# Filler matmuls added to the tensor-engine program of the first two pipeline steps

A Trainium2 kernel in raw Bass, reviewed for correctness before it was run.

## The reference

~~~python
import numpy as np
import jax
import jax.numpy as jnp
def _softmax(x, axis=-1):
    return jax.nn.softmax(x, axis=axis)
def _gelu(x):
    return jax.nn.gelu(x, approximate=True)
def _silu(x):
    return jax.nn.silu(x)
def _sigmoid(x):
    return jax.nn.sigmoid(x)
def _layernorm(x, axis=-1, eps=1e-05):
    m = jnp.mean(x, axis=axis, keepdims=True)
    v = jnp.var(x, axis=axis, keepdims=True)
    return (x - m) / jnp.sqrt(v + eps)
def _scatter_add(tgt, idx, src, axis=0):
    return tgt.at[idx].add(src)
def _segment_sum(src, seg, n):
    return jax.ops.segment_sum(src, seg, n)
kernel_name = 'mk_vit_tower_cls_d1_tok_img1024_r4_43019d'
def setup_inputs(seed: int=0):
    np.random.seed(seed)
    _w = jnp.asarray
    def _rec_inputs():
        import jax
        import jax.numpy as jnp
        _rk = jax.random.key(seed)
        x = -0.00016672 + 0.999947 * jax.random.normal(jax.random.fold_in(_rk, 1), (64, 3, 224, 224), jnp.float32)
        cls_tok = 0.02 * jax.random.normal(jax.random.fold_in(_rk, 5), (1, 1, 256), jnp.float32)
        return (x, cls_tok)
    x, cls_tok = _rec_inputs()
    def _L0_tok_setup():
        import jax, jax.numpy as jnp
        import numpy as np
        P = 16
        DIM = 256
        CH = 3
        H = W_IMG = 96
        BATCH = 64
        PATCH_DIM = CH * P * P
        def positional_embedding(dim):
            d = dim // 2
            w = jnp.power(10000.0 * jnp.ones(d, dtype=jnp.float32), 2.0 * jnp.arange(d, dtype=jnp.float32) / d)
            sin = jnp.sin(w)
            cos = jnp.cos(w)
            return jnp.stack([sin, cos], axis=1).reshape(-1)
        key = jax.random.key(seed)
        k1, k2, k3 = jax.random.split(key, 3)
        x = jax.random.normal(k1, (BATCH, CH, H, W_IMG), dtype=jnp.float32)
        W = jax.random.normal(k2, (DIM, PATCH_DIM), dtype=jnp.float32) * (1.0 / np.sqrt(PATCH_DIM))
        b = jax.random.normal(k3, (DIM,), dtype=jnp.float32) * 0.02
        return {'x': x, 'W': W, 'b': b}
    _L0_tok_all = _L0_tok_setup()
    _L0_tok_in = {k: v for k, v in _L0_tok_all.items() if k in ('W', 'b')}
    del _L0_tok_all
    def _L0_attn_setup():
        import jax, jax.numpy as jnp
        import numpy as np
        NUM_HEADS = 16
        def _stablemax3_s(x):
            pos = 1.0 + x * (1.0 + 0.5 * x * (1.0 + x / 3.0))
            neg = 1.0 / (1.0 - x * (1.0 - 0.5 * x * (1.0 - x / 3.0)))
            return jnp.where(x >= 0, pos, neg)
        def stablemax3(logits, axis=-1):
            logits = logits - jnp.max(logits, axis=axis, keepdims=True)
            s = _stablemax3_s(logits)
            return s / jnp.sum(s, axis=axis, keepdims=True)
        key = jax.random.key(seed)
        k1, k2, k3 = jax.random.split(key, 3)
        B, S, D = (2, 512, 256)
        x = jax.random.normal(k1, (B, S, D), dtype=jnp.float32)
        w_qkv = jax.random.normal(k2, (3 * D, D), dtype=jnp.float32) * 0.02
        w_out = jax.random.normal(k3, (D, D), dtype=jnp.float32) * 0.02
        b_out = jnp.zeros((D,), dtype=jnp.float32)
        return {'x': x, 'w_qkv': w_qkv, 'w_out': w_out, 'b_out': b_out}
    _L0_attn_all = _L0_attn_setup()
    _L0_attn_in = {k: v for k, v in _L0_attn_all.items() if k in ('w_qkv', 'w_out', 'b_out')}
    del _L0_attn_all
    def _L0_ffn_setup():
        import jax, jax.numpy as jnp
        import numpy as np
        B, S, D, F, E = (4, 512, 256, 1024, 4)
        key = jax.random.key(seed)
        ks = jax.random.split(key, 8)
        sd = 1.0 / np.sqrt(D)
        sf = 1.0 / np.sqrt(F)
        return {'x': jax.random.normal(ks[0], (B, S, D), dtype=jnp.float32), 'W1': jax.random.uniform(ks[1], (E, D, F), jnp.float32, -sd, sd), 'b1': jax.random.uniform(ks[2], (E, F), jnp.float32, -sd, sd), 'W2': jax.random.uniform(ks[3], (E, F, D), jnp.float32, -sf, sf), 'b2': jax.random.uniform(ks[4], (E, D), jnp.float32, -sf, sf), 'Wu': jax.random.uniform(ks[5], (D, 1), jnp.float32, -sd, sd), 'bu': jax.random.uniform(ks[6], (1,), jnp.float32, -sd, sd)}
    _L0_ffn_all = _L0_ffn_setup()
    _L0_ffn_in = {k: v for k, v in _L0_ffn_all.items() if k in ('W1', 'b1', 'W2', 'b2', 'Wu', 'bu')}
    del _L0_ffn_all
    return {'x': x, 'cls_tok': cls_tok, 'L0_tok_W': _L0_tok_in['W'], 'L0_tok_b': _L0_tok_in['b'], 'L0_attn_w_qkv': _L0_attn_in['w_qkv'], 'L0_attn_w_out': _L0_attn_in['w_out'], 'L0_attn_b_out': _L0_attn_in['b_out'], 'L0_ffn_W1': _L0_ffn_in['W1'], 'L0_ffn_b1': _L0_ffn_in['b1'], 'L0_ffn_W2': _L0_ffn_in['W2'], 'L0_ffn_b2': _L0_ffn_in['b2'], 'L0_ffn_Wu': _L0_ffn_in['Wu'], 'L0_ffn_bu': _L0_ffn_in['bu']}
def reference(x, cls_tok, L0_tok_W, L0_tok_b, L0_attn_w_qkv, L0_attn_w_out, L0_attn_b_out, L0_ffn_W1, L0_ffn_b1, L0_ffn_W2, L0_ffn_b2, L0_ffn_Wu, L0_ffn_bu):
    import jax
    import jax.numpy as jnp
    def _L0_tok_ref(x, W, b):
        import jax, jax.numpy as jnp
        import numpy as np
        P = 16
        DIM = 256
        CH = 3
        H = W_IMG = 96
        BATCH = 64
        PATCH_DIM = CH * P * P
        def positional_embedding(dim):
            d = dim // 2
            w = jnp.power(10000.0 * jnp.ones(d, dtype=jnp.float32), 2.0 * jnp.arange(d, dtype=jnp.float32) / d)
            sin = jnp.sin(w)
            cos = jnp.cos(w)
            return jnp.stack([sin, cos], axis=1).reshape(-1)
        n, c, h_full, w_full = x.shape
        h, w = (h_full // P, w_full // P)
        patches = x.reshape(n, c, h, P, w, P)
        patches = patches.transpose(0, 2, 4, 3, 5, 1)
        patches = patches.reshape(n, h * w, P * P * c)
        y = jnp.einsum('npd,ed->npe', patches, W) + b
        pos = positional_embedding(DIM)
        return y + pos
    def _L0_attn_ref(x, w_qkv, w_out, b_out):
        import jax, jax.numpy as jnp
        import numpy as np
        NUM_HEADS = 16
        def _stablemax3_s(x):
            pos = 1.0 + x * (1.0 + 0.5 * x * (1.0 + x / 3.0))
            neg = 1.0 / (1.0 - x * (1.0 - 0.5 * x * (1.0 - x / 3.0)))
            return jnp.where(x >= 0, pos, neg)
        def stablemax3(logits, axis=-1):
            logits = logits - jnp.max(logits, axis=axis, keepdims=True)
            s = _stablemax3_s(logits)
            return s / jnp.sum(s, axis=axis, keepdims=True)
        B, S, D = x.shape
        H = NUM_HEADS
        hd = D // H
        scale = hd ** (-0.5)
        qkv = x @ w_qkv.T
        qkv = qkv.reshape(B, S, 3, H, hd)
        qkv = jnp.transpose(qkv, (2, 0, 3, 1, 4))
        q, k, v = (qkv[0], qkv[1], qkv[2])
        attn = jnp.einsum('bhsd,bhtd->bhst', q, k) * scale
        attn = stablemax3(attn, axis=-1)
        out = jnp.einsum('bhst,bhtd->bhsd', attn, v)
        out = jnp.transpose(out, (0, 2, 1, 3)).reshape(B, S, D)
        return out @ w_out.T + b_out
    def _L0_ffn_ref(x, W1, b1, W2, b2, Wu, bu):
        import jax, jax.numpy as jnp
        import numpy as np
        B, S, D, F, E = (4, 512, 256, 1024, 4)
        n_exp = W1.shape[0]
        seq = x.shape[1]
        u = jax.nn.sigmoid(jnp.einsum('bsd,do->bso', x, Wu) + bu)[..., 0]
        k = jnp.clip(jnp.ceil(u * n_exp), 1, n_exp).astype(jnp.int32)
        h = jax.nn.relu(jnp.einsum('bsd,edf->bsef', x, W1) + b1)
        y = jnp.einsum('bsef,efd->bsed', h, W2) + b2
        s_idx = jnp.arange(seq)
        out = jnp.zeros_like(x)
        for i in range(1, n_exp + 1):
            e_idx = (s_idx + i - 1) % n_exp
            y_i = jnp.take_along_axis(y, e_idx[None, :, None, None], axis=2)[:, :, 0, :]
            w = jnp.where(k >= i, u / i, 0.0)
            out = out + w[..., None] * y_i
        return out
    h = _L0_tok_ref(x, L0_tok_W, L0_tok_b)
    h = jnp.concatenate([jnp.broadcast_to(cls_tok, (h.shape[0], 1, h.shape[2])), h], axis=1)
    h = h + _L0_attn_ref(_layernorm(h, axis=-1), L0_attn_w_qkv, L0_attn_w_out, L0_attn_b_out)
    h = h + _L0_ffn_ref(_layernorm(h, axis=-1), L0_ffn_W1, L0_ffn_b1, L0_ffn_W2, L0_ffn_b2, L0_ffn_Wu, L0_ffn_bu)
    return h
_drawn_inputs = setup_inputs
def setup_inputs(seed=0):
    import zlib
    import numpy as np
    out = dict(_drawn_inputs(seed))
    spreads = {'L0_attn_b_out': (0.0, 0.1)}
    factors = {'cls_tok': 30.098, 'L0_tok_b': 3.385, 'L0_ffn_b1': 8.0, 'L0_ffn_b2': 6.837}
    for name, (base, spread) in spreads.items():
        noise = np.random.default_rng([zlib.crc32(name.encode()), seed]).standard_normal(out[name].shape)
        drawn = base * np.exp(spread * noise) if base else spread * noise
        out[name] = jnp.asarray(drawn.astype(out[name].dtype))
    for name, factor in factors.items():
        out[name] = (out[name] * factor).astype(out[name].dtype)
    return out
~~~

## The kernel before

This version passed the check below.

Parts that the change does not touch are left out, as marked.

~~~python
from contextlib import ExitStack
import concourse.bass as bass
from concourse import mybir
F32 = mybir.dt.float32
ACT = mybir.ActivationFunctionType
ALU = mybir.AluOpType
AX = mybir.AxisListType
P = 128
EPS = 1e-5
LN3 = 1.0986122886681098
def vit_block(nc, xT, cls_tok, w_tok, b_tok, pos, w_qk, w_v, w_o, b_o, w1, b1, w2, b2, wu, bu,
              ident_in, head_mask_in, class_mask_in, out):
    B, _, KT, SP_ = xT.shape
    D = w_tok.shape[2]
    DK = D // P
    H, HD = 16, D // 16
    S = SP_ - 1
    HB = SP_ // 2
    E, _, _, F = w1.shape
    FB = F // P
    PAIRS = B // 2
    N = 2 * S
    NPAD = N + 2
    NB = -(-N // 32)
    NROW = NB * 32
    GP = 200
    UNITS = E * FB
    rows_of = (HB, S - HB)
    LAST = PAIRS - 1
    RING, RING2, RINGT = 6, 8, 5
    with ExitStack() as ctx:
        def sb(name, shape):
            return ctx.enter_context(nc.sbuf_tensor(name, shape, F32))
        def sem(name):
            return ctx.enter_context(nc.semaphore(name))
# ... lines 36 to 83 left out
        w1_sums = nc.dram_tensor("w1_sums", (E, FB // 2, P, 4, P), F32, kind="Internal").ap()
        w2_sums = nc.dram_tensor("w2_sums", (E, 4, P, FB // 2 * P), F32, kind="Internal").ap()
        ps = ctx.enter_context(nc.psum_tensor("ps", [P, 8, 512], F32))
        U0, U1, Y0, Y1 = 4, 5, 6, 7
        HOMES = (dict(embed0=U0, embed1=U1, mean=Y0, var=Y1, q00=U0, k00=Y0, q10=U1, k10=Y1, q01=U0, k01=Y0, q11=U1, k11=Y1, v0=U0, v1=U1,
# ... lines 89 to 93 left out
        SPARE = 400
        LOW_HOMES = ((U0, 0, U0, 0, U0, U0, U0, U0), (0,) * 8, (0,) * 8)
        HK = KT // 2
# ... lines 97 to 243 left out
        COUPLES = FB // 2
        STEP = E * COUPLES
        PRODUCTS = 7
# ... lines 247 to 251 left out
        PLACES = {2: ((0, 0, 4),), 3: ((1, 0, 4),), 4: ((2, 0, 4),), 5: ((3, 0, 4),), 6: ((4, 0, 4),), 7: ((5, 0, 3),),
# ... lines 253 to 259 left out
        CONSTS = 5
        LATE = 4 + E
        POOL_CONSTS = 9
        PREP = 4
        STORES = 4 * (DK + 1)
        LAST_STORES = 4 * DK * 2
        FINAL = PAIRS * E - 1
# ... lines 267 to 1166 left out
        def _(pe):
# ... lines 1168 to 1175 left out
                old, w = c - 1, w1s[:, (c - 1) % 2]
                wait(pe, upv_kept, c)
                if ends:
                    pe.wait_ge(wz_in[old % 2], 32 * (old // 2 + 1))
                    ins = add_product(up_first(old), w[:, 5], xt13[:, old // STEP % 2, 1])
                if begins:
                    pe.wait_ge(xn2_ready, c // STEP + 1)
                    pe.wait_ge(zb_ready, 1)
                    pe.wait_ge(wx_in[c % 2], 32 * (c // 2 + 1))
                    ins = add_product(up_first(c), w1s[:, c % 2, 0], tokens(c, 0, 0), start=True)
                ins.then_inc(up_first_done, 1)
                if ends:
                    wait(pe, u1_ready, old)
                    pe.wait_ge(xt_ready, at(old // STEP, 4, 4))
                    add_product(up_second[:, S:N], w[:, 4], xt13[:, old // STEP % 2, 0], start=True)
                    add_product(up_second[:, 0:S], w[:, 3], xt4[:]).then_inc(up_second_done, 1)
            def up_half_2(c, ends, begins):
                old, w = c - 1, w1s[:, (c - 1) % 2]
                if begins:
                    pe.wait_ge(xt_ready, at(c // STEP, 4, 3))
                    wait(pe, upx_kept, c)
                    pe.wait_ge(up1_kept, c + 1)
                    add_product(up_first(c), w1s[:, c % 2, 1], tokens(c, 0, 1)).then_inc(up_first_done, 1)
                if ends:
                    pe.wait_ge(u2_ready, c)
                    add_product(up_second[:, S:N], w[:, 6], tokens(old, 1, 1))
                    add_product(up_second[:, 0:S], w[:, 2], tokens(old, 1, 0), start=True).then_inc(up_second_done, 1)
            def product(x, k, g_from, g_to):
                first, last = x * COUPLES, x * COUPLES + COUPLES - 1
                if (x, k, g_from) == (0, 0, 0):
                    pe.wait_ge(q_max_ready, at(1, 4, 4))
                if (k, g_from) == (0, 0):
                    wait(pe, d1_ready, x)
                    pe.wait_ge(r1_ready, last)
                if (k, g_from) == (1, 0):
                    pe.wait_ge(t_ready, 4 * last - 1)
                    pe.wait_ge(down1_kept, x + 1)
                if (k, g_from) == (2, 0):
                    pe.wait_ge(downv_kept, x + 1)
                if (k, g_from) == (3, 0):
                    pe.wait_ge(downx_kept, x + 1)
                if (k, g_from) == (4, 0):
                    pe.wait_ge(t_ready, 4 * last + 4)
                if (k, g_from) == (5, 0):
                    pe.wait_ge(d2_ready, x + 1)
                if k in (0, 6, 4) and g_from == 0:
                    pe.wait_ge(wa_in[(0, 6, 4).index(k)], 16 * (x + 1))
                if k in (3, 1, 2, 5) and g_from == 0:
                    pe.wait_ge(ws_in[(3, 1, 2, 5).index(k)], 16 * (x + 1))
                place = down_both[:, S:N] if k in (3, 5) else down_both[:, 0:S]
                for g in range(g_from, g_to):
                    c = first + g
                    s = w_s[:, :, g]
                    if (k, c) == (0, last):
                        pe.wait_ge(r1_ready, last + 1)
                    if (k, c) == (1, last):
                        pe.wait_ge(t_ready, 4 * last + 3)
                    lhs = (w_a[:, 0, g], s[:, 1], s[:, 2], s[:, 0], w_a[:, 2, g], s[:, 3], w_a[:, 1, g])[k]
                    rhs = (hidden(c)[:, 0:S], hidden(c)[:, S:N], hidden_t(c, 1), hidden_t(c, 0), hidden_t(c, 2), hidden2(c)[:, S:N], hidden2(c)[:, 0:S])[k]
                    ins = add_product(place, lhs, rhs, start=g == 0 and k in (0, 3, 6))
                if g_to == COUPLES:
                    ins.then_inc(prod_done, 1)
            def gap(b, k, *free):
                img, o, half = block_of(b, k)
                pe.wait_ge(k_ready, at(b, 4, 2 * img + 2))
                pe.wait_ge(q_max_ready, at(b, 4, 2 * img + 2))
                for w in free:
                    pe.wait_ge(*w)
                for j in range(2):
                    for r in range(4):
                        ins = mm(ps[0:HB, r, j * S:(j + 1) * S], k_one[32 * r:32 * r + 32, o, j, img * S + half * HB:img * S + (half + 1) * HB],
                                 q_max[32 * r:32 * r + 32, o, j, img * S:(img + 1) * S], start=True, stop=True)
                ins.then_inc(gap_done, 1)
            def lowest(f, k, *free):
                img, o, half = block_of(f, k)
                rows = rows_of[half]
                pe.wait_ge(q_ready, at(f, 4, 2 * img + o + 1))
                pe.wait_ge(k_ready, at(f, 4, 2 * img + o + 1))
                for w in free:
                    pe.wait_ge(*w)
                first = img * S + half * HB
                for j in range(2):
                    for r in range(4):
                        ins = mm(low_block(f, k)[0:rows, r, j * S:(j + 1) * S], q_max[32 * r:32 * r + 32, o, j, first:first + rows],
                                 k_one[32 * r:32 * r + 32, o, j, img * S:(img + 1) * S], start=True, stop=True)
                ins.then_inc(low_done, 1)
            def weigh(b, a, *free):
                img, o = a // 2, a % 2
                wait(pe, whole_ready, at(b, 8, 2 * a))
                pe.wait_ge(probs_ready, at(b, 8, 2 * a + 2))
                pe.wait_ge(v_ready, at(b, 2, img + 1))
                for w in free:
                    pe.wait_ge(*w)
                for c in range(2):
                    for half in range(2):
                        for r in range(4):
                            ins = mm(weighed(b, a)[32 * r:32 * r + 32, c * S:(c + 1) * S], v[0:rows_of[half], img, half, 8 * o + 2 * r + c, :],
                                     probs[0:rows_of[half], (2 * a + half) % 4, 2 * r + 1 - c, :], start=half == 0, stop=half == 1)
                ins.then_inc(av_done, 1)
            def keep_busy(count):
                for _ in range(count):
                    mm(ps[:, 3, SPARE:SPARE + 112], mean_w[:], mean_w[:, 0:112], start=True, stop=True)
            def embed_first():
                pe.wait_ge(pool_const, 1)
                keep_busy(8)
                for kk in range(KT):
                    pe.wait_ge(first_in[kk], 32)
                    for m in range(DK):
                        ins = mm(bank(f"embed{m}", 0)[:, 0:2 * (S - 1)], wtok[:, kk, m * P:(m + 1) * P], x[:, :, kk, 1:S], start=kk == 0, stop=kk == KT - 1)
                        if kk == KT - 1:
                            ins.then_inc(emb_done, 1)
            def embed(f, m, *free):
                pe.wait_ge(x_in, at(f, 16, 0))
                for w in free:
                    pe.wait_ge(*w)
                for kk in range(KT):
                    ins = mm(bank(f"embed{m}", f)[:, 0:2 * (S - 1)], wtok[:, kk, m * P:(m + 1) * P], pixels(f)[:, :, kk, 1:S], start=kk == 0, stop=kk == KT - 1)
                ins.then_inc(emb_done, 1)
            def embed_product(f, k, *free):
                if k == 0:
                    pe.wait_ge(es_ready, 4)
                    pe.wait_ge(pt_ready, at(f - 2, 4, 4))
                if k == 1:
                    pe.wait_ge(emb1_kept, f - 1)
                if k == 2:
                    pe.wait_ge(embv_kept, f - 1)
                if k == 3:
                    pe.wait_ge(embx_kept, f - 1)
                if k == 5:
                    pe.wait_ge(h_ready, at(f, 2, 1))
                for w in free:
                    pe.wait_ge(*w)
                place = emb_both[:, S - 1:2 * (S - 1)] if k in (3, 5) else emb_both[:, 0:S - 1]
                for kk in range(HK):
                    a11, a12, a22 = wtok[:, kk, 0:P], wtok[:, HK + kk, 0:P], wtok[:, HK + kk, P:2 * P]
                    s1, s2, s3, s4 = (wtok_s[:, i, kk] for i in range(4))
                    b11, b21, t2, b22 = (x[:, a, i * HK + kk, 1:S] for a in range(2) for i in range(2))
                    t1, t3, t4 = (pix_t[:, i, kk, 1:S] for i in range(3))
                    lhs, rhs = ((a11, b11), (s2, t2), (s3, t3), (s1, t1), (a22, t4), (s4, b22), (a12, b21))[k]
                    ins = add_product(place, lhs, rhs, start=kk == 0 and k in (0, 3, 6))
                if k not in (3, 5):
                    ins.then_inc(emb7_done, 1)
            def mean(f, *free):
                pe.wait_ge(hs_ready, at(f, 1, 1))
                for w in free:
                    pe.wait_ge(*w)
                mm(bank("mean", f)[:, 0:N], mean_w[:], sums_of(f)[:, 0], start=True, stop=True).then_inc(mean_done, 1)
            def variance(f, *free):
                pe.wait_ge(sqs_ready, at(f, 1, 1))
                for w in free:
                    pe.wait_ge(*w)
                mm(bank("var", f)[:, 0:N], mean_w[:], sums_of(f)[:, 0], start=True, stop=True).then_inc(var_done, 1)
            def mean2(b, *free):
                pe.wait_ge(hs2_ready, at(b, 1, 1))
                for w in free:
                    pe.wait_ge(*w)
                mm(bank("mean2", b)[:, 0:N], mean_w[:], xn2[:, b % 2, 0, :], start=True, stop=True).then_inc(mean2_done, 1)
            def variance2(b, *free):
                pe.wait_ge(sqs2_ready, at(b, 1, 1))
                for w in free:
                    pe.wait_ge(*w)
                mm(bank("var2", b)[:, 0:N], mean_w[:], xn2[:, b % 2, 0, :], start=True, stop=True).then_inc(var2_done, 1)
            def gate_logit(b, *free):
                pe.wait_ge(zs_ready, at(b, 1, 1))
                for w in free:
                    pe.wait_ge(*w)
                mm(bank("z", b)[:, 0:N], ones[:], hc[:, 0, :], start=True, stop=True).then_inc(z_done, 1)
            def project(f, name, o, img, *free):
                pe.wait_ge(xn_ready, at(f, 1, 1))
                pe.wait_ge(w_in, 16 * 3)
                for w in free:
                    pe.wait_ge(*w)
                column = (name == "k") * D + o * P
                for kk in range(DK):
                    ins = mm(bank(f"{name}{o}{img}", f)[:, 0:S], wqk[:, kk, column:column + P], xn[:, kk, img * S:(img + 1) * S], start=kk == 0, stop=kk == DK - 1)
                ins.then_inc(q_done if name == "q" else k_done, 1)
            def project_v(f, img, *free):
                for w in free:
                    pe.wait_ge(*w)
                for half in range(2):
                    first = img * S + half * HB
                    for kk in range(DK):
                        ins = mm(bank(f"v{img}", f)[0:HB, half * D:(half + 1) * D], xn[:, kk, first:first + HB], wv[:, kk, :], start=kk == 0, stop=kk == DK - 1)
                ins.then_inc(v_done, 1)
            def project_out(b, m, *free):
                pe.wait_ge(att_ready, at(b, 4, 4))
                for w in free:
                    pe.wait_ge(*w)
                for kk in range(DK):
                    ins = mm(bank(f"out{m}", b)[:, 0:N], wo[:, kk, m * P:(m + 1) * P], att[:, kk, :], start=kk == 0, stop=kk == DK - 1)
                ins.then_inc(out_done, 1)
            def lows_to_columns(f, img, *free):
                for w in free:
                    pe.wait_ge(*w)
                for half in range(2):
                    ins = transpose(bank(f"low_t{img}", f)[:, half * HB:half * HB + rows_of[half]], lows[0:rows_of[half], img, half, :], rows_of[half])
                ins.then_inc(lowT_done, 1)
            def first_step():
                embed_first()
                pe.wait_ge(pool_const, POOL_CONSTS)
                mean(0)
                embed(1, 0)
                variance(0)
                embed(1, 1)
                for o in range(2):
                    project(0, "q", o, 0)
                    project(0, "k", o, 0)
                mean(1)
                lowest(0, 0, (q_ready, 2), (k_ready, 2))
                lowest(0, 1, (hc_ready, 2), (h_ready, at(1, 2, 2)))
                lowest(0, 2, (low_ready, 1))
                lowest(0, 3, (low_ready, 2))
                for o in range(2):
                    project(0, "q", o, 1, (low_ready, 3))
                    project(0, "k", o, 1)
                pe.wait_ge(const_in, 16 * CONSTS)
                lows_to_columns(0, 0, (low_ready, 4))
                variance(1)
            def second_step():
                def read(halves):
                    return (poly_ready, halves)
                gap(0, 0, (vt_ready, 2))
                project_v(0, 0, (q_ready, 3))
                project_v(0, 1, (q_ready, 4))
                lowest(0, 4, (v_ready, 2), (k_ready, 4))
                gap(0, 1, read(2))
                lowest(0, 5, (low_ready, 5))
                gap(0, 2, read(4))
                lowest(0, 6, (low_ready, 6))
                gap(0, 3, read(6))
                lowest(0, 7, (low_ready, 7))
                lows_to_columns(0, 1, (low_ready, 8))
                weigh(0, 0)
                gap(0, 4, read(8))
                project(1, "q", 0, 0)
                project(1, "k", 0, 0)
                gap(0, 5, read(10))
                weigh(0, 1, (whole_ready, 2))
                project(1, "q", 1, 0, (q_ready, at(1, 4, 1)))
                project(1, "k", 1, 0, (k_ready, at(1, 4, 1)))
                gap(0, 6, read(12))
                gap(0, 7, read(14))
                weigh(0, 2, (whole_ready, 4))
                project(1, "q", 0, 1, (q_ready, at(1, 4, 2)))
                project(1, "k", 0, 1, (k_ready, at(1, 4, 2)))
                project(1, "q", 1, 1, (q_max_ready, 4))
                lowest(1, 0, read(16))
                weigh(0, 3, (whole_ready, 6))
                lowest(1, 1, (low_ready, at(1, 8, 1)))
                project(1, "k", 1, 1, (k_ready, at(1, 4, 3)))
                project_out(0, 0, (q_ready, at(1, 4, 3)))
                project_out(0, 1, (q_ready, at(1, 4, 4)))
                lowest(1, 2, (low_ready, at(1, 8, 2)))
                project_v(1, 0, (k_ready, at(1, 4, 4)))
                mean2(0)
                lowest(1, 3, (low_ready, at(1, 8, 3)))
                project_v(1, 1, (whole_ready, 8))
                variance2(0)
                lowest(1, 4, (low_ready, at(1, 8, 4)))
                lows_to_columns(1, 0, (v_ready, at(1, 2, 2)))
                embed_product(2, 0)
                lowest(1, 5, (low_ready, at(1, 8, 5)))
                embed_product(2, 1)
                embed_product(2, 2)
                lowest(1, 6, (low_ready, at(1, 8, 6)))
                gate_logit(0)
                embed_product(2, 3)
                embed_product(2, 4)
                lowest(1, 7, (low_ready, at(1, 8, 7)))
                lows_to_columns(1, 1, (low_ready, at(1, 8, 8)), (q_max_ready, at(1, 4, 2)))
            def step(pair, has_b, has_f, has_n, has_t):
                if pair == -1:
                    return first_step()
                if pair == 0:
                    return second_step()
                b, f, n, t = pair, pair + 1, pair - 1, pair - 2
                place = [0]
                def experts(count):
                    for j in range(place[0], place[0] + count):
                        c = n * STEP + j // 2
                        ending = c >= 1 and (has_n or has_t and j < 2)
                        if ending or has_n:
                            (up_half_1, up_half_2)[j % 2](c, ending, has_n)
                        for i in (0, 1):
                            x = n * E + j // FB - 1 - i
                            if x >= 0 and x < FINAL:
                                for part in PLACES.get(j % FB + i * FB, ()):
                                    product(x, *part)
                    place[0] += count
                def read(halves):
                    return (poly_ready, at(b, 16, halves))
                experts(1)
                if has_b:
                    gap(b, 0, (low_ready, at(b, 8, 8)), (zb_ready, at(n, 1, 1)), (q_max_ready, at(b, 4, 4)))
                experts(1)
                if has_f:
                    embed_product(f, 5)
                    embed_product(f, 6)
                experts(1)
                if has_b:
                    gap(b, 1, read(2))
                experts(1)
                if has_f:
                    mean(f, read(3))
                experts(1)
                if has_b:
                    gap(b, 2, read(4), *([(hc_ready, at(f, 1, 1))] if has_f else []))
                experts(1)
                if has_f:
                    variance(f, read(5))
                experts(1)
                if has_b:
                    gap(b, 3, read(6), *([(vt_ready, at(f, 1, 1))] if has_f else []))
                experts(1)
                experts(1)
                if has_b:
                    weigh(b, 0)
                    gap(b, 4, read(8))
                experts(1)
                if has_f:
                    project(f, "q", 0, 0, read(9))
                    project(f, "k", 0, 0, read(9))
                experts(1)
                if has_b:
                    gap(b, 5, read(10), *([(q_ready, at(f, 4, 1)), (k_ready, at(f, 4, 1))] if has_f else []))
                experts(1)
                if has_f:
                    project(f, "q", 1, 0, read(11))
                    project(f, "k", 1, 0, read(11))
                experts(1)
                if has_b:
                    weigh(b, 1)
                    gap(b, 6, read(12), *([(q_ready, at(f, 4, 2)), (k_ready, at(f, 4, 2))] if has_f else []))
                experts(1)
                if has_f:
                    project_v(f, 0, read(13))
                experts(1)
                if has_b:
                    gap(b, 7, read(14), *([(v_ready, at(f, 2, 1))] if has_f else []))
                    weigh(b, 2)
                experts(1)
                experts(1)
                if has_f:
                    lowest(f, 0, read(16))
                experts(1)
                if has_f:
                    project(f, "q", 0, 1, (low_ready, at(f, 8, 1)))
                    project(f, "k", 0, 1, (low_ready, at(f, 8, 1)))
                experts(1)
                if has_f:
                    lowest(f, 1, (low_ready, at(f, 8, 1)), (q_ready, at(f, 4, 3)), (k_ready, at(f, 4, 3)))
                if has_b:
                    weigh(b, 3)
                experts(1)
                if has_f:
                    project(f, "q", 1, 1, (low_ready, at(f, 8, 2)))
                experts(1)
                if has_f:
                    lowest(f, 2, (low_ready, at(f, 8, 2)), (q_ready, at(f, 4, 4)))
                experts(1)
                if has_f:
                    project(f, "k", 1, 1, (low_ready, at(f, 8, 3)))
                experts(1)
                if has_f:
                    lowest(f, 3, (low_ready, at(f, 8, 3)), (k_ready, at(f, 4, 4)))
                experts(1)
                if has_b:
                    project_out(b, 0, (low_ready, at(f, 8, 4)) if has_f else read(16))
                    project_out(b, 1, (low_ready, at(f, 8, 4)) if has_f else read(16))
                experts(1)
                if has_f:
                    lowest(f, 4, (low_ready, at(f, 8, 4)), (h2_ready, at(b, 2, 2)))
                experts(1)
                if has_b:
                    mean2(b, (low_ready, at(f, 8, 5)) if has_f else (h2_ready, at(b, 2, 2)))
                if has_f:
                    lows_to_columns(f, 0, (low_ready, at(f, 8, 5)))
                if pair + 2 < PAIRS:
                    embed_product(pair + 2, 0, (whole_ready, at(b, 8, 8)))
                experts(1)
                if has_f:
                    lowest(f, 5, (low_ready, at(f, 8, 5)), (q_max_ready, at(f, 4, 2)), (hc2_ready, at(b, 1, 1)))
                experts(1)
                if has_b:
                    variance2(b, (low_ready, at(f, 8, 6)) if has_f else (hc2_ready, at(b, 1, 1)))
                if pair + 2 < PAIRS:
                    embed_product(pair + 2, 1)
                experts(1)
                if has_f:
                    lowest(f, 6, (low_ready, at(f, 8, 6)), (vt2_ready, at(b, 1, 1)))
                experts(1)
                if has_f:
                    project_v(f, 1, (low_ready, at(f, 8, 7)))
                if pair + 2 < PAIRS:
                    embed_product(pair + 2, 2)
                experts(1)
                if has_f:
                    lowest(f, 7, (low_ready, at(f, 8, 7)), (v_ready, at(f, 2, 2)))
                experts(1)
                if has_f:
                    lows_to_columns(f, 1, (low_ready, at(f, 8, 8)))
                if has_b:
                    gate_logit(b, (low_ready, at(f, 8, 8)) if has_f else (vt2_ready, at(b, 1, 1)))
                if pair + 2 < PAIRS:
                    embed_product(pair + 2, 3)
                    embed_product(pair + 2, 4)
            def final_products():
                pe.wait_ge(final_in, 32)
                pe.wait_ge(poly_ready, at(PAIRS, 16, 0))
                for m in range(DK):
                    for g in range(COUPLES):
                        c = FINAL * COUPLES + g
                        pe.wait_ge(r1_ready, c + 1)
                        mm(final_y(m), (w_a[:, 0, g], final_a[:, 1, g])[m], hidden(c), start=g == 0, stop=False)
                        pe.wait_ge(r2_ready, c + 1)
                        if (m, g) == (1, 0):
                            pe.wait_ge(wa_in[2], 16 * PAIRS * E)
                        ins = mm(final_y(m), (final_a[:, 0, g], w_a[:, 2, g])[m], hidden2(c), start=False, stop=g == COUPLES - 1)
                    ins.then_inc(final_done, 1)
            run_steps(step)
            final_products()
def kernel(x, cls_tok, L0_tok_W, L0_tok_b, L0_attn_w_qkv, L0_attn_w_out, L0_attn_b_out, L0_ffn_W1, L0_ffn_b1,
           L0_ffn_W2, L0_ffn_b2, L0_ffn_Wu, L0_ffn_bu):
    import numpy as np
    import concourse.bacc as bacc
    from concourse.bass_utils import run_bass_kernel_spmd
    x = np.asarray(x)
    n, c, hh, ww = x.shape
    ps = 16
    gh, gw = hh // ps, ww // ps
    s, d, e = gh * gw + 1, L0_tok_W.shape[0], L0_ffn_W1.shape[0]
    hb = (s + 1) // 2
    k = c * ps * ps
    def tiles(a):
        a = np.asarray(a)
        return a.reshape(-1, 128, a.shape[1]).transpose(1, 0, 2)
    xT = np.zeros((n, k, 2 * hb), x.dtype)
    xT[:, :, 1:s] = x.reshape(n, c, gh, ps, gw, ps).transpose(0, 3, 5, 1, 2, 4).reshape(n, k, s - 1)
    xT = xT.reshape(n, k // 128, 128, 2 * hb).transpose(0, 2, 1, 3)
    qkv = np.asarray(L0_attn_w_qkv)
    half = d // 2
    freq = np.power(10000.0, 2.0 * np.arange(half) / half).astype(np.float32).astype(np.float64)
    pos = np.stack([np.sin(freq), np.cos(freq)], axis=1).reshape(-1).astype(np.float32)
    rows = np.arange(128)
    head_mask = np.stack([(rows // 16) % 2 == 0, (rows // 16) % 2 == 1], axis=1).astype(np.float32)
    token = np.arange(2)[:, None] * hb + np.arange(hb)[None, :]
    class_mask = (token[..., None] % e == np.arange(e)) & (token[..., None] < s)
    class_mask = class_mask.transpose(1, 0, 2).reshape(hb, 2 * e).astype(np.float32)
    arrays = {
        "xT": xT,
        "cls_tok": np.asarray(cls_tok).reshape(1, d),
        "w_tok": tiles(np.asarray(L0_tok_W).T),
        "b_tok": L0_tok_b,
        "pos": pos,
        "w_qk": tiles(qkv[:2 * d].T),
        "w_v": tiles(qkv[2 * d:].T),
        "w_o": tiles(np.asarray(L0_attn_w_out).T),
        "b_o": L0_attn_b_out,
        "w1": np.stack([tiles(w) for w in np.asarray(L0_ffn_W1)]),
        "b1": np.asarray(L0_ffn_b1).reshape(e, -1, 128).transpose(2, 0, 1),
        "w2": np.stack([tiles(w) for w in np.asarray(L0_ffn_W2)]),
        "b2": L0_ffn_b2,
        "wu": np.asarray(L0_ffn_Wu).reshape(d),
        "bu": L0_ffn_bu,
        "ident": np.eye(128, dtype=np.float32),
        "head_mask": head_mask,
        "class_mask": class_mask,
    }
    arrays = {name: np.ascontiguousarray(a) for name, a in arrays.items()}
    nc = bacc.Bacc("TRN2", target_bir_lowering=False, num_devices=1)
    args = [nc.dram_tensor("in_" + name, a.shape, mybir.dt.from_np(a.dtype), kind="ExternalInput").ap() for name, a in arrays.items()]
    rows_padded = -(-n * s // 512) * 512
    out = nc.dram_tensor("out_rows", (rows_padded, d), F32, kind="ExternalOutput").ap()
# ... lines 1649 to 1652 left out
~~~

## The change

The change keeps TensorE active through the waits of the prologue and of pair 0's attention step, where no expert products exist to fill them. It calls the existing `keep_busy` helper at points where the engine would idle, with counts sized to each wait. Each filler multiplies the constant `mean_w` by itself into spare columns of PSUM bank 3 and the result is never read. The aim is to hold the array clock at its warm rate, leaving the computed values unchanged.

~~~diff
--- before.py
+++ after.py
@@ -1372,8 +1372,9 @@
                 ins.then_inc(lowT_done, 1)
             def first_step():
                 embed_first()
                 pe.wait_ge(pool_const, POOL_CONSTS)
+                keep_busy(6)
                 mean(0)
                 embed(1, 0)
                 variance(0)
                 embed(1, 1)
@@ -1403,27 +1404,33 @@
                 gap(0, 2, read(4))
                 lowest(0, 6, (low_ready, 6))
                 gap(0, 3, read(6))
                 lowest(0, 7, (low_ready, 7))
+                keep_busy(5)
                 lows_to_columns(0, 1, (low_ready, 8))
                 weigh(0, 0)
                 gap(0, 4, read(8))
+                keep_busy(5)
                 project(1, "q", 0, 0)
                 project(1, "k", 0, 0)
                 gap(0, 5, read(10))
                 weigh(0, 1, (whole_ready, 2))
+                keep_busy(7)
                 project(1, "q", 1, 0, (q_ready, at(1, 4, 1)))
                 project(1, "k", 1, 0, (k_ready, at(1, 4, 1)))
                 gap(0, 6, read(12))
+                keep_busy(9)
                 gap(0, 7, read(14))
                 weigh(0, 2, (whole_ready, 4))
                 project(1, "q", 0, 1, (q_ready, at(1, 4, 2)))
                 project(1, "k", 0, 1, (k_ready, at(1, 4, 2)))
                 project(1, "q", 1, 1, (q_max_ready, 4))
                 lowest(1, 0, read(16))
+                keep_busy(6)
                 weigh(0, 3, (whole_ready, 6))
                 lowest(1, 1, (low_ready, at(1, 8, 1)))
                 project(1, "k", 1, 1, (k_ready, at(1, 4, 3)))
+                keep_busy(3)
                 project_out(0, 0, (q_ready, at(1, 4, 3)))
                 project_out(0, 1, (q_ready, at(1, 4, 4)))
                 lowest(1, 2, (low_ready, at(1, 8, 2)))
                 project_v(1, 0, (k_ready, at(1, 4, 4)))
@@ -1436,13 +1443,15 @@
                 embed_product(2, 0)
                 lowest(1, 5, (low_ready, at(1, 8, 5)))
                 embed_product(2, 1)
                 embed_product(2, 2)
+                keep_busy(4)
                 lowest(1, 6, (low_ready, at(1, 8, 6)))
                 gate_logit(0)
                 embed_product(2, 3)
                 embed_product(2, 4)
                 lowest(1, 7, (low_ready, at(1, 8, 7)))
+                keep_busy(5)
                 lows_to_columns(1, 1, (low_ready, at(1, 8, 8)), (q_max_ready, at(1, 4, 2)))
             def step(pair, has_b, has_f, has_n, has_t):
                 if pair == -1:
                     return first_step()
~~~

## The check

The check is the build for the chip, then a run in the instruction-level simulator with its race detector on. The run must end, and the outputs must be finite and agree with the reference within bounds. The ways it can end:

A. it passes
B. a data race: two accesses to the same memory (SBUF, PSUM or DRAM) that nothing orders, a PSUM bank conflict among them
C. a semaphore race: a wait that different increments can meet, or an increment or clear that is not ordered with a wait and can change what the wait sees
D. deadlock or hang: instructions wait on each other for ever, whether the build finds the cycle, the simulator stops, or the run times out
E. NaN or inf turns up in an output or on the way
F. wrong values: finite, but they differ from the reference by more than the check allows
G. a read of memory that was never written or still holds another tile's data, or an access out of bounds
H. the build refuses the kernel: no space, an operand or instruction that the hardware rules do not allow, or a check of the builder such as low-precision accumulation
I. the chip stops the program with an error

## The review, before the run

The change adds no semaphore increments and no waits. It adds 50 matmuls: 6 in `first_step` and 44 in `second_step`. Each is `mm(ps[:, 3, SPARE:SPARE + 112], mean_w[:], mean_w[:, 0:112], start=True, stop=True)`, on bank 3, columns 400 to 511, all 128 partitions.

**Safe points**
- Operands: `mean_w` is read-only here. `embed_first` waits `pool_const` ≥ 1 before its own fillers, and `first_step` waits `POOL_CONSTS` before the new ones.
- Bounds: 400 + 112 = 512, exactly the bank's end. With S = 197, `gap` and `lowest` use columns 0 to 393, so no bytes overlap.
- Counts: no filler carries `then_inc`, so every `at(...)` value is unchanged. With no new wait, no new deadlock is possible.
- Written bits: `start=True` clears bank 3's bits over all four quadrants. The `gap` and `lowest` matmuls are single start/stop products. No accumulation loop has a filler inside it.
- The `emb_both` products go on after `keep_busy(4)`, but interleaved `lowest(1, …)` calls write banks 0 to 3, so `emb_both` cannot live in bank 3. Product 3 restarts it anyway.
- `project_v` uses all 512 columns. `lowest(1, 3)` follows `project_v(1, 0)` without waiting for `v_ready`, so that bank lies outside 0 to 3.
- Values: nothing reads columns 400 and up of bank 3.
- `keep_busy(6)` in `first_step`: the visible PE work before it is `embed_first`, in `U0` and `U1`, plus the old fillers. Bank 3 has no reader yet.

**Doubtful: bank 3 in `second_step`**

`gap` writes `ps[0:HB, r, j * S:(j + 1) * S]` for r = 0 to 3, so it fills bank 3 on partitions 0 to 98, which touches all four quadrants. The consumer reads it on another engine and reports through `poly_ready`, two halves per gap. The next gap waits on that, for example `gap(0, 4, read(8))`.

Trace the first new filler there:
1. `gap(0, 3, read(6))` fills banks 0 to 3 and raises `gap_done`. Its readers finish at `poly_ready` 8.
2. `lowest(0, 7, (low_ready, 7))` goes to `U0`. Its wait covers the readers of `lowest(0, 6)`, which was issued before `gap(0, 3)`.
3. `keep_busy(5)` writes bank 3 with no wait.
4. `poly_ready` 8 is first waited on later, at `gap(0, 4, read(8))`.

TensorE therefore writes bank 3 while another engine may be reading the same bank in the same quadrants, and nothing orders the two. The Trainium skill's page "PSUM — Partial Sum Buffer" says such a collision depends on bank and quadrant, not address, and that disjoint columns still collide.

The same holds elsewhere:
- `keep_busy(9)` sits directly between `gap(0, 6, read(12))` and `gap(0, 7, read(14))`, exactly while halves 13 and 14 are read.
- `keep_busy(5)` after `gap(0, 4, …)` has the same form.
- `keep_busy(6)` after `lowest(1, 0, read(16))` and `keep_busy(5)` after `lowest(1, 7, …)` race the readers of blocks whose home is bank 0, so they cover banks 0 to 3.

The old code seems to order PSUM by bank. `embed_product` waits `embx_kept` at k = 3, although product 3 writes the other column half and only product 4 overwrites the kept one. `product` does the same with `downx_kept`. The old `keep_busy(8)` ran only while bank 3 was unused.

The remaining doubt is whether the detector works by bank or by bytes. By bytes, nothing overlaps and the run passes. Least trust goes to `keep_busy(5)` after `lowest(0, 7)` and `keep_busy(9)` after `gap(0, 6)`.

Chances: A 0.25, B 0.68, C 0.01, D 0.01, E 0.01, F 0.01, G 0.01, H 0.01, I 0.01.

Forecast: B

## The result

The version failed with a data race.

~~~text
PsumBankConflict: PSUM bank conflict (core 0): PE WRITE(ps) and the earlier Activation READ(ps) both use PSUM bank 3, partitions 0-31, and nothing orders them: the earlier instruction is Activation instruction #54 and engine PE is only synchronized with Activation instructions through #50. Two engines may not access one 2048-byte PSUM bank within the same 32-partition quadrant at the same time, reads included and whether or not their bytes overlap (here partitions 0-98 on Activation and 0-127 on PE): the bank is one single-ported RAM per partition and the hardware does not arbitrate. On trn2 the NEFF runs to completion and NRT reports TRAINIUM_NC_ERROR_TYPE_PSUM_COLLISION (NRT_EXEC_COMPLETED_WITH_ERR, code 1004), a colliding read can return corrupted data and a colliding Activation or DVE write is mostly dropped; measured for every pairing of a PE write, an Activation read or write and a DVE read or write in one block, clean across quadrants and across banks. Order the two with a semaphore wait, or put them on different banks. (neuron-cc's scheduler fences such pairs, in a pass concourse does not run; Tile serializes the accesses to each PSUM bank.)
Prior Instruction I-13709 : ACT Activation wait:S[gap_done]>=4 out=[dt.float32@probs_set+5516:[[6304, 99], [1, 788]]] in=[dt.float32@ps_set+1024:[[4096, 99], [512, 2], [1, 394]], 1.5, 1, 0] func=ActivationFunctionType.Square  update:S[square_ready]++1
Current Instruction I-37037 :  PE Matmult out=[dt.float32@ps_set+1936:[[4096, 128], [1, 112]]] in=[dt.float32@mean_w_set:[[128, 128], [1, 112]], dt.float32@mean_w_set:[[128, 128], [1, 128]]] start_tensor_calc=True stop_tensor_calc=True tile_size=(128, 128) tile_position=(0, 0) 
~~~

## The repair

A later version passed the same check. Against the failing version:

~~~diff
--- before.py
+++ after.py
@@ -1266,24 +1266,24 @@
                 pe.wait_ge(v_ready, at(b, 2, img + 1))
                 for w in free:
                     pe.wait_ge(*w)
                 for c in range(2):
                     for half in range(2):
                         for r in range(4):
                             ins = mm(weighed(b, a)[32 * r:32 * r + 32, c * S:(c + 1) * S], v[0:rows_of[half], img, half, 8 * o + 2 * r + c, :],
                                      probs[0:rows_of[half], (2 * a + half) % 4, 2 * r + 1 - c, :], start=half == 0, stop=half == 1)
                 ins.then_inc(av_done, 1)
-            def keep_busy(count):
+            def keep_busy(count, place):
                 for _ in range(count):
-                    mm(ps[:, 3, SPARE:SPARE + 112], mean_w[:], mean_w[:, 0:112], start=True, stop=True)
+                    mm(ps[:, place, SPARE:SPARE + 112], mean_w[:], mean_w[:, 0:112], start=True, stop=True)
             def embed_first():
                 pe.wait_ge(pool_const, 1)
-                keep_busy(8)
+                keep_busy(8, 3)
                 for kk in range(KT):
                     pe.wait_ge(first_in[kk], 32)
                     for m in range(DK):
                         ins = mm(bank(f"embed{m}", 0)[:, 0:2 * (S - 1)], wtok[:, kk, m * P:(m + 1) * P], x[:, :, kk, 1:S], start=kk == 0, stop=kk == KT - 1)
                         if kk == KT - 1:
                             ins.then_inc(emb_done, 1)
             def embed(f, m, *free):
                 pe.wait_ge(x_in, at(f, 16, 0))
                 for w in free:
@@ -1367,19 +1367,19 @@
             def lows_to_columns(f, img, *free):
                 for w in free:
                     pe.wait_ge(*w)
                 for half in range(2):
                     ins = transpose(bank(f"low_t{img}", f)[:, half * HB:half * HB + rows_of[half]], lows[0:rows_of[half], img, half, :], rows_of[half])
                 ins.then_inc(lowT_done, 1)
             def first_step():
                 embed_first()
                 pe.wait_ge(pool_const, POOL_CONSTS)
-                keep_busy(6)
+                keep_busy(6, Y0)
                 mean(0)
                 embed(1, 0)
                 variance(0)
                 embed(1, 1)
                 for o in range(2):
                     project(0, "q", o, 0)
                     project(0, "k", o, 0)
                 mean(1)
                 lowest(0, 0, (q_ready, 2), (k_ready, 2))
@@ -1399,65 +1399,63 @@
                 project_v(0, 0, (q_ready, 3))
                 project_v(0, 1, (q_ready, 4))
                 lowest(0, 4, (v_ready, 2), (k_ready, 4))
                 gap(0, 1, read(2))
                 lowest(0, 5, (low_ready, 5))
                 gap(0, 2, read(4))
                 lowest(0, 6, (low_ready, 6))
                 gap(0, 3, read(6))
                 lowest(0, 7, (low_ready, 7))
-                keep_busy(5)
                 lows_to_columns(0, 1, (low_ready, 8))
                 weigh(0, 0)
                 gap(0, 4, read(8))
-                keep_busy(5)
+                keep_busy(5, U1)
                 project(1, "q", 0, 0)
                 project(1, "k", 0, 0)
                 gap(0, 5, read(10))
                 weigh(0, 1, (whole_ready, 2))
-                keep_busy(7)
+                keep_busy(7, U0)
                 project(1, "q", 1, 0, (q_ready, at(1, 4, 1)))
                 project(1, "k", 1, 0, (k_ready, at(1, 4, 1)))
                 gap(0, 6, read(12))
-                keep_busy(9)
+                keep_busy(9, U0)
                 gap(0, 7, read(14))
                 weigh(0, 2, (whole_ready, 4))
                 project(1, "q", 0, 1, (q_ready, at(1, 4, 2)))
                 project(1, "k", 0, 1, (k_ready, at(1, 4, 2)))
                 project(1, "q", 1, 1, (q_max_ready, 4))
                 lowest(1, 0, read(16))
-                keep_busy(6)
                 weigh(0, 3, (whole_ready, 6))
                 lowest(1, 1, (low_ready, at(1, 8, 1)))
                 project(1, "k", 1, 1, (k_ready, at(1, 4, 3)))
-                keep_busy(3)
                 project_out(0, 0, (q_ready, at(1, 4, 3)))
                 project_out(0, 1, (q_ready, at(1, 4, 4)))
                 lowest(1, 2, (low_ready, at(1, 8, 2)))
                 project_v(1, 0, (k_ready, at(1, 4, 4)))
                 mean2(0)
                 lowest(1, 3, (low_ready, at(1, 8, 3)))
                 project_v(1, 1, (whole_ready, 8))
                 variance2(0)
                 lowest(1, 4, (low_ready, at(1, 8, 4)))
                 lows_to_columns(1, 0, (v_ready, at(1, 2, 2)))
                 embed_product(2, 0)
                 lowest(1, 5, (low_ready, at(1, 8, 5)))
                 embed_product(2, 1)
                 embed_product(2, 2)
-                keep_busy(4)
+                keep_busy(4, Y0)
                 lowest(1, 6, (low_ready, at(1, 8, 6)))
                 gate_logit(0)
                 embed_product(2, 3)
                 embed_product(2, 4)
                 lowest(1, 7, (low_ready, at(1, 8, 7)))
-                keep_busy(5)
-                lows_to_columns(1, 1, (low_ready, at(1, 8, 8)), (q_max_ready, at(1, 4, 2)))
+                pe.wait_ge(q_max_ready, at(1, 4, 2))
+                keep_busy(5, U0)
+                lows_to_columns(1, 1, (low_ready, at(1, 8, 8)))
             def step(pair, has_b, has_f, has_n, has_t):
                 if pair == -1:
                     return first_step()
                 if pair == 0:
                     return second_step()
                 b, f, n, t = pair, pair + 1, pair - 1, pair - 2
                 place = [0]
                 def experts(count):
                     for j in range(place[0], place[0] + count):
~~~

## Which parts matter

Each of these was run through the same check:

- only the part of the repair at lines 1428 to 1432 (from `keep_busy(6)`) of the failing version: failed with a data race, as before

## Why

**The fault.** `keep_busy` writes `ps[:, 3, SPARE:SPARE + 112]`, that is bank 3 on all 128 partitions. The new calls in `second_step` issue that write with no wait of their own for whoever may still be reading bank 3. The spare columns 400 to 511 avoid every byte that is read, but the rule goes by bank and quadrant.

**Matching the message to the code**
- The PE output starts at element 1936 = 3 × 512 + 400 and is 112 wide, with `mean_w` as both operands. It is a filler.
- The Activation input starts at element 1024, the start of bank 2, with pattern `[[4096, 99], [512, 2], [1, 394]]`. It is 394 columns of banks 2 and 3 on 99 partitions.
- That Square waits for `gap_done` ≥ 4. `gap` increments `gap_done` once per call, and the fourth call is `gap(0, 3, read(6))`. So the Square reads the second half of that gap's result.

**Which filler.** Between `gap(0, 3, read(6))` and `gap(0, 4, read(8))` the only filler call is the `keep_busy(5)` after `lowest(0, 7, (low_ready, 7))`. `gap(0, 4, read(8))` rewrites bank 3 itself and passed before the change, so every later filler stands behind a wait that covers this Square. Which of the five matmuls was reported is not shown.

**Order of events.** `gap(0, 3)` raises `gap_done` to 4 and Activation starts reading. PE goes on to `lowest(0, 7)`, which waits for `low_ready` 7 and for q and k of pair 0. None of these covers the Square of `gap(0, 3)`. PE then issues the filler into bank 3. The tool puts this as Activation #54 against synchronisation through #50.

**The repair.** Deleting the `keep_busy(5)` after `lowest(0, 7)` removes the reported conflict. No filler is then written to bank 3 between `gap(0, 3, read(6))` and the wait of `gap(0, 4, read(8))`.

By the same reading (none of these run alone), the other fillers in `second_step` appear to have had the same fault:
- the calls of 5, 7 and 9 after `gap(0, 4)`, `gap(0, 5)` and `gap(0, 6)`, each ahead of the next gap's `read(...)`;
- the calls of 6, 3, 4 and 5 that follow `lowest(1, 0)`, `lowest(1, 1)`, `lowest(1, 5)` and `lowest(1, 7)`. `LOW_HOMES` gives pair 1 home 0 and each block spans four banks, so these fall in banks 0 to 3.

The repair drops the calls of 6 and 3 and moves the others to `U0`, `U1` or `Y0` through the new `place` argument. These are different banks, so this is a cure and does not merely silence the check. For the last filler it also moves the wait on `q_max_ready` from `lows_to_columns` to before the filler, presumably because `U0` is free only then.

**The partial run.** Lines 1428 to 1432, from `keep_busy(6)` to `keep_busy(3)`, contain only the two deletions of 6 and 3. Applied alone they still failed with a data race. That agrees with the trace, since the reported filler comes earlier in PE's program.

**Probably not needed.** `keep_busy(8, 3)` in `embed_first` stays in bank 3 and passes. The move of `keep_busy(6)` in `first_step` to `Y0` has nothing to do with the message: the failing run got past that filler, and no earlier reader of bank 3 is visible (not run alone).

**Not settled.** The bank homes for pair 1 are left out, so why each new bank is free at its place cannot be read off; only the passing run shows it. Which changes beyond the first deletion are each necessary was not run.

## On a chip

Yes, it can do harm on a chip: the Trainium skill's "PSUM — Partial Sum Buffer" page reports measured `PSUM_COLLISION` errors (status 1004) and corrupted reads when a TensorE write meets a ScalarE read in one bank and quadrant, disjoint columns included. A corrupted Square would feed the attention values. Whether the two accesses really coincide in time on silicon is not shown.

## The review in hindsight

The review was right on the cause, the place and the letter. The deciding step was asking what PE had waited for when it reached the filler: "`poly_ready` 8 is first waited on later, at `gap(0, 4, read(8))`". It then applied the bank and quadrant rule rather than stopping at "no bytes overlap". It also saw that the `low_ready` wait in `lowest(0, 7)` belongs to `lowest(0, 6)`, issued before `gap(0, 3)`; the message confirms that it does not cover the reader. The first of the two places it trusted least is the filler the message points to.

Its list of further places was incomplete. It left out `keep_busy(7)` after `weigh(0, 1)`, `keep_busy(3)` before `project_out(0, 0)` and `keep_busy(4)` before `lowest(1, 6)`. The same question about the next `read(...)` or `low_ready` wait points to the same gap there, and the repair moves or deletes all three.

Its open doubt, bank or bytes, is answered by the message: "whether or not their bytes overlap".

## What to carry to other kernels

A matmul whose result nobody reads is still a PSUM write, so check it against every access by another engine to its bank in the quadrants it touches, not only to its columns. When filler work is placed in a wait, find the semaphore that frees its bank and see whether PE has passed that wait yet; a wait on the next line comes too late. A helper that was safe where it was first called, before the bank had readers, must be checked again at each new call.
